# A change to a kernel

A Trainium2 kernel in Tile for eight cores. Each change is traced through the code before it is run; then its result is given, and at the end why.

## The inputs

From the reference program:

~~~python
kernel_name = 'mk_adaln_d1_jaxref_r4_a8c630'
_drawn_inputs = setup_float32
def setup_float32(seed: int=0):
    np.random.seed(seed)
    _w = jnp.asarray
    def _L0_attn_setup():
        import jax, jax.numpy as jnp
        import numpy as np
        B, S, DIM = (2, 512, 256)
        H, DH = (16, 64)
        WIN = 128
        key = jax.random.key(0)
        k1, k2, k3 = jax.random.split(key, 3)
        x = jax.random.normal(k1, (B, S, DIM), dtype=jnp.float32)
        Wqkv = jax.random.normal(k2, (DIM, 3 * H * DH), dtype=jnp.float32) * DIM ** (-0.5)
        Wout = jax.random.normal(k3, (H * DH, DIM), dtype=jnp.float32) * (H * DH) ** (-0.5)
        return {'x': x, 'Wqkv': Wqkv, 'Wout': Wout}
    _L0_attn_in = _L0_attn_setup()
    def _L0_ffn_setup():
        import math
        import jax, jax.numpy as jnp
        import numpy as np
        B, L, D, FF, E, K = (4, 512, 256, 1024, 8, 2)
        CAPACITY_FACTOR = 1.25
        T = B * L
        CAP = math.ceil(CAPACITY_FACTOR * T * K / E)
        key = jax.random.key(0)
        ks = jax.random.split(key, 7)
        return {'h': jax.random.normal(ks[0], (B, L, D), dtype=jnp.float32), 'gate_w': 0.02 * jax.random.normal(ks[1], (E, D), dtype=jnp.float32), 'gate_b': jnp.zeros((E,), dtype=jnp.float32), 'W1': 0.02 * jax.random.normal(ks[2], (E, D, FF), dtype=jnp.float32), 'b1': jnp.zeros((E, FF), dtype=jnp.float32), 'W2': 0.02 * jax.random.normal(ks[3], (E, FF, D), dtype=jnp.float32), 'b2': jnp.zeros((E, D), dtype=jnp.float32)}
    _L0_ffn_in = _L0_ffn_setup()
    _L0_c = _w((lambda *s: np.random.randn(*s).astype(np.float32) * 0.05)(2, 256))
    _L0_wmod = _w((lambda *s: np.random.randn(*s).astype(np.float32) * 0.05)(256, 6 * 256) * 256 ** (-0.5))
    _d = {'L0_attn_x': _L0_attn_in['x'], 'L0_attn_Wqkv': _L0_attn_in['Wqkv'], 'L0_attn_Wout': _L0_attn_in['Wout'], 'L0_ffn_gate_w': _L0_ffn_in['gate_w'], 'L0_ffn_gate_b': _L0_ffn_in['gate_b'], 'L0_ffn_W1': _L0_ffn_in['W1'], 'L0_ffn_b1': _L0_ffn_in['b1'], 'L0_ffn_W2': _L0_ffn_in['W2'], 'L0_ffn_b2': _L0_ffn_in['b2'], 'L0_c': _L0_c, 'L0_wmod': _L0_wmod}
    _x0 = _d['L0_attn_x']
    _d['L0_attn_x'] = jax.random.normal(jax.random.fold_in(jax.random.key(0), 1), (2, 2048, 256), dtype=_x0.dtype)
    del _x0
    return _d
def setup_float32(seed=0):
    import zlib
    import numpy as np
    out = dict(_drawn_inputs(seed))
    spreads = {'L0_ffn_gate_b': (0.0, 0.8), 'L0_ffn_b1': (0.0, 0.8), 'L0_ffn_b2': (0.0, 0.8)}
    factors = {'L0_ffn_gate_w': 5.811, 'L0_ffn_W1': 7.522, 'L0_ffn_W2': 6.024}
    for name, (base, spread) in spreads.items():
        noise = np.random.default_rng([zlib.crc32(name.encode()), seed]).standard_normal(out[name].shape)
        drawn = base * np.exp(spread * noise) if base else spread * noise
        out[name] = jnp.asarray(drawn.astype(out[name].dtype))
    for name, factor in factors.items():
        out[name] = (out[name] * factor).astype(out[name].dtype)
    return out
def setup_inputs():
    return {k: jnp.asarray(v).astype(jnp.bfloat16) for k, v in setup_float32(0).items()}
~~~

## The kernel

This version passes the check below. Parts that the changes do not touch are left out, as marked.

~~~python
from contextlib import ExitStack
import concourse.bass as bass
import concourse.tile as tile
from concourse import mybir
BF = mybir.dt.bfloat16
HF = mybir.dt.float16
F32 = mybir.dt.float32
U32 = mybir.dt.uint32
I32 = mybir.dt.int32
ACTF = mybir.ActivationFunctionType
ALU = mybir.AluOpType
AX = mybir.AxisListType
ENG = mybir.EngineType
# ... lines 14 to 19 left out
def kernel(tc, ins, outs):
# ... lines 21 to 24 left out
    W1, b1, W2, b2 = ins["L0_ffn_W1"], ins["L0_ffn_b1"], ins["L0_ffn_W2"], ins["L0_ffn_b2"]
# ... lines 26 to 30 left out
    with tc.sbuf_pool(name="const", bufs=1) as cp, tc.sbuf_pool(name="work", bufs=2) as wp, \
            ExitStack() as es:
        pools = {}
        def open_psum(**tags):
            if pools:
                pools["es"].close()
            pools["es"] = es.enter_context(ExitStack())
            pools["p"] = pools["es"].enter_context(tc.psum_pool(name="ps%d" % len(tags), bufs=1))
            pools["b"] = tags
        def psum(tag, shape, dt, name):
            return pools["p"].tile(shape, dt, name=name, tag=tag, bufs=pools["b"][tag])
        def ta():
            return "a" if "a" in pools["b"] else "x"
        open_psum(s=2, a=3, acc=1)
        nc.scalar.preload_act_table_set("natural_log_exp_and_others")
        x_sb = cp.tile([128, 5, 256], BF, name="x_sb")
        hs = ((q_s * 4 + 15) % 16) * 128
        nc.sync.dma_start(out=x_sb[:, 1:5, :], in_=x[0, bass.ds(q_s * 512, 512), :].rearrange("(n p) d -> p n d", p=128))
        nc.sync.dma_start(out=x_sb[:, 0, :], in_=x[0, bass.ds(hs, 128), :])
        cT = cp.tile([128, 2], BF, name="cT")
        nc.scalar.dma_start(out=cT[:], in_=c[0, :].rearrange("(k p) -> p k", p=128))
        wmod_sb = cp.tile([128, 2, 1536], BF, name="wmod_sb")
        wmod_r = wmod[:, :].rearrange("(k p) e -> p k e", p=128)
        nc.scalar.dma_start(out=wmod_sb[:, :, 0:512], in_=wmod_r[:, :, 0:512])
        wqkv_sb = cp.tile([128, 2, 3072], BF, name="wqkv_sb")
        for j in (2, 1, 0):
            nc.sync.dma_start(out=wqkv_sb[:, :, j * 1024:(j + 1) * 1024],
                              in_=Wqkv[:, j * 1024:(j + 1) * 1024].rearrange("(k p) e -> p k e", p=128))
        nc.sync.dma_start(out=wmod_sb[:, :, 512:1536], in_=wmod_r[:, :, 512:1536])
        wout_sb = cp.tile([128, 8, 256], BF, name="wout_sb")
        nc.sync.dma_start(out=wout_sb[:], in_=Wout[:, :].rearrange("(k p) e -> p k e", p=128))
        gw8 = cp.tile([8, 256], BF, name="gw8")
        nc.sync.dma_start(out=gw8[:], in_=gate_w[:, :])
        gbias = cp.tile([128, 8], BF, name="gbias")
# ... lines 65 to 72 stand in the diff
            nc.sync.dma_start(out=w1_sb[:, e], in_=W1[e].rearrange("(k p) f -> p k f", p=128))
            nc.sync.dma_start(out=w2_sb[:, e], in_=W2[e].rearrange("(k p) d -> p k d", p=128))
        ones_f = cp.tile([128, 128], F32, name="ones_f")
        nc.gpsimd.memset(ones_f[:], 1.0)
        ident = cp.tile([128, 128], F32, name="ident")
        nc.gpsimd.affine_select(out=ident[:], in_=ones_f[:], compare_op=ALU.is_equal, fill=0.0, base=0,
# ... lines 79 to 81 left out
        ident_b = cp.tile([128, 128], BF, name="ident_b")
        nc.vector.tensor_copy(ident_b[:], ident[:])
        ones_b = cp.tile([128, 128], BF, name="ones_b")
        nc.vector.memset(ones_b[:], 1.0)
        tri_b = cp.tile([128, 128], BF, name="tri_b")
        nc.gpsimd.affine_select(out=tri_b[:], in_=ones_b[:], compare_op=ALU.is_ge, fill=0.0, base=0,
                                pattern=[[1, 128]], channel_multiplier=-1)
        iota8 = cp.tile([128, 8], F32, name="iota8")
        nc.gpsimd.iota(iota8[:], pattern=[[1, 8]], base=0, channel_multiplier=0, allow_small_or_imprecise_dtypes=True)
        iotaS = cp.tile([128, 512], HF, name="iotaS")
        nc.gpsimd.iota(iotaS[:], pattern=[[1, 512]], base=0, channel_multiplier=0, allow_small_or_imprecise_dtypes=True)
        iota1 = cp.tile([128, 256], HF, name="iota1")
        nc.gpsimd.iota(iota1[:], pattern=[[1, 256]], base=1, channel_multiplier=0, allow_small_or_imprecise_dtypes=True)
# ... lines 95 to 119 left out
        scB = cp.tile([128, 2, 128], BF, name="scB")
        nc.vector.tensor_copy(scB[:], sc[:].unsqueeze(2).to_broadcast([128, 2, 128]))
        modT = cp.tile([128, 6, 2], F32, name="modT")
# ... lines 123 to 130 left out
        sa, sb = modT[:, 0, :], modT[:, 3, :]
        ca1 = cp.tile([128, 2], F32, name="ca1")
        cb1 = cp.tile([128, 2], F32, name="cb1")
        nc.vector.tensor_scalar(out=ca1[:], in0=modT[:, 1, :], scalar1=1.0, scalar2=None, op0=ALU.add)
        def gate(out_, in_, shape, name):
            sg = wp.tile(shape, F32, name="sg" + name, bufs=1)
            nc.vector.tensor_scalar(out=sg[:], in0=in_, scalar1=0.0, scalar2=None, op0=ALU.is_ge)
            nc.vector.tensor_scalar(out=sg[:], in0=sg[:], scalar1=2.0, scalar2=-1.0, op0=ALU.mult, op1=ALU.add)
            ab = wp.tile(shape, F32, name="ab" + name, bufs=1)
            nc.vector.tensor_tensor(out=ab[:], in0=in_, in1=sg[:], op=ALU.mult)
            nc.vector.tensor_scalar(out=ab[:], in0=ab[:], scalar1=0.25, scalar2=None, op0=ALU.max)
            nc.vector.tensor_tensor(out=out_, in0=ab[:], in1=sg[:], op=ALU.mult)
        def rows_gate(gi, name):
            gp = psum("a", [128, 512], F32, "gp")
            for k in range(2):
                nc.tensor.matmul(gp[:, 0:256], lhsT=scB[:, k, :], rhs=wmod_sb[:, k, gi * 256:(gi + 1) * 256],
                                 start=(k == 0), stop=(k == 1))
            g = cp.tile([128, 256], F32, name=name)
            gate(g[:], gp[:, 0:256], [128, 256], "r")
            return g
# ... lines 151 to 163 left out
        hT = cp.tile([128, 2, 640], HF, name="hT")
        for i in range(5):
            nc.vector.tensor_scalar(out=h_n[:, i, :], in0=x_sb[:, i, :], scalar1=mv1[:, i, 0:1], scalar2=rs1[:, i:i + 1],
                                    op0=ALU.subtract, op1=ALU.mult)
        for k in range(2):
            tp = psum("a", [128, 1024], HF, "tp")
            for i in range(5):
                nc.tensor.transpose(tp[:, i * 128:(i + 1) * 128], h_n[:, i, k * 128:(k + 1) * 128], ident_h[:])
            if k == 0:
                nc.scalar.activation(out=hT[:, k, :], in_=tp[:, 0:640], func=ACTF.Identity, scale=ca1[:, k:k + 1],
                                     bias=sa[:, k:k + 1])
            else:
                nc.vector.tensor_scalar(out=hT[:, k, :], in0=tp[:, 0:640], scalar1=ca1[:, k:k + 1], scalar2=sa[:, k:k + 1],
                                        op0=ALU.mult, op1=ALU.add)
        qT = cp.tile([128, 8, 512], HF, name="qT", tag="kq")
        kT = cp.tile([128, 8, 640], HF, name="kT")
        v_sb = cp.tile([128, 5, 16, 65], HF, name="v_sb")
        nc.gpsimd.memset(v_sb[:, :, :, 64:65], 1.0)
        nc.gpsimd.tensor_scalar(out=v_sb[:, 0, :, 64:65], in0=v_sb[:, 0, :, 64:65], scalar1=flag[:, 0:1], scalar2=None,
                                op0=ALU.mult)
        def v_half(j, hf):
            ps = psum("a", [128, 512], F32, "vps")
            for k in range(2):
                nc.tensor.matmul(ps[:], lhsT=hT[:, k, j * 128:(j + 1) * 128],
                                 rhs=wqkv_sb[:, k, 2048 + hf * 512:2048 + (hf + 1) * 512], start=(k == 0), stop=(k == 1))
            dst = v_sb[:, j, hf * 8:hf * 8 + 8, 0:64]
            src = ps[:].rearrange("p (h d) -> p h d", d=64)
            if j == 0:
                nc.vector.tensor_scalar(out=dst, in0=src, scalar1=flag[:, 0:1], scalar2=None, op0=ALU.mult)
            elif hf == 0:
# ... lines 194 to 218 stand in the diff
            sgn = 1 if b == 0 else -1
            nc.gpsimd.affine_select(out=msk[:, b, :], in_=ones_f[:], compare_op=ALU.is_ge, fill=0.0,
                                    base=(-1 if b == 0 else 0), pattern=[[-sgn, 128]], channel_multiplier=sgn)
        def attn_scores(hf, p):
            ps = psum("s", [128, 2, 512], F32, "sps")
            for (j, i0, i1, s0) in ((0, 0, 1, 0), (1, 0, 2, 1), (2, 1, 2, 3)):
                for h in range(2):
                    r = slice(h * 64, h * 64 + 64)
                    nc.tensor.matmul(ps[:, h, s0 * 128:(s0 + i1 - i0) * 128],
                                     lhsT=kT[r, p, (2 * hf + j) * 128:(2 * hf + j + 1) * 128],
                                     rhs=qT[r, p, (2 * hf + i0) * 128:(2 * hf + i1) * 128], start=True, stop=True)
            pt = wp.tile([128, 2, 2, 2, 128], HF, name="pt", bufs=4)
            nc.scalar.activation(out=pt[:].rearrange("p a b c d -> p a (b c d)"), in_=ps[:], func=ACTF.Exp, scale=0.125)
            for b in range(2):
                sgn = 1 if b == 0 else -1
                if b == 1 and hf == 1 and p % 2 == 0:
                    m = msk[:, b, :].unsqueeze(1).unsqueeze(1).to_broadcast([128, 2, 2, 128])
                    nc.vector.tensor_tensor(out=pt[:, :, :, b, :], in0=pt[:, :, :, b, :], in1=m, op=ALU.mult)
                else:
                    nc.gpsimd.affine_select(out=pt[:, :, :, b, :], in_=pt[:, :, :, b, :], compare_op=ALU.is_ge, fill=0.0,
                                            base=(-1 if b == 0 else 0), pattern=[[0, 2], [0, 2], [-sgn, 128]],
                                            channel_multiplier=sgn)
            return pt
        def attn_av(hf, p, pt):
            ops = psum("a", [128, 2, 2, 65], F32, "ops")
# ... lines 244 to 248 left out
            rec = rec_all[:, hf, p].unsqueeze(3)
            nc.vector.reciprocal(out=rec, in_=ops[:, :, :, 64:65])
            o = wp.tile([128, 2, 128], HF, name="o", bufs=4)
            nc.vector.tensor_tensor(out=o[:].rearrange("q i (h d) -> q i h d", d=64),
                                    in0=ops[:, :, :, 0:64], in1=rec.to_broadcast([128, 2, 2, 64]), op=ALU.mult)
            return o
        def attn_tr(hf, p, o):
            tp = psum("a", [128, 256], HF, "otp")
            for i in range(2):
                nc.tensor.transpose(tp[:, i * 128:(i + 1) * 128], o[:, i, :], ident_h[:])
            oT = wp.tile([128, 256], HF, name="oT", bufs=4)
            if p % 2 == 0:
                nc.scalar.copy(out=oT[:], in_=tp[:])
# ... lines 262 to 264 left out
        def attn_proj(p, oT, acc):
            for i in range(2):
                nc.tensor.matmul(acc[:, i, :], lhsT=oT[:, i * 128:(i + 1) * 128], rhs=woutg[:, p, :],
                                 start=(p == 0 and i == 0), stop=(p == 7 and i == 1), skip_group_check=True)
# ... lines 269 to 278 stand in the diff
            sbB = wp.tile([128, 2, 128], F32, name="sbB", bufs=1)
            for k in range(2):
                nc.tensor.transpose(ps[:, k * 8:(k + 1) * 8], gw8[:, k * 128:(k + 1) * 128], ident_b[0:8, 0:8])
            nc.vector.tensor_copy(gwTf[:].rearrange("p a b -> p (a b)"), ps[:, 0:16])
            for k in range(2):
                nc.vector.tensor_scalar(out=gwm[:, k, :], in0=gwTf[:, k, :], scalar1=cb1[:, k:k + 1], scalar2=None, op0=ALU.mult)
            nc.vector.tensor_copy(sbB[:], sb.unsqueeze(2).to_broadcast([128, 2, 128]))
            ps2 = psum("a", [128, 512], F32, "cstp")
            for k in range(2):
                nc.tensor.matmul(ps2[:, 0:8], lhsT=sbB[:, k, :], rhs=gwTf[:, k, :], start=(k == 0), stop=(k == 1))
# ... lines 289 to 299 stand in the diff
        lg = cp.tile([128, 4, 8], F32, name="lg")
        def post_x1(hf, acc):
            nc.vector.tensor_tensor(out=x1[:, 2 * hf:2 * hf + 2, :], in0=acc[:], in1=x_sb[:, 1 + 2 * hf:3 + 2 * hf, :], op=ALU.add)
        def post_ln(hf):
            st = wp.tile([128, 2, 6], F32, name="st")
            mv = wp.tile([128, 2, 2], F32, name="mv")
            for i in range(2):
                nc.vector.bn_stats(out=st[:, i, :], in_=x1[:, 2 * hf + i, :])
            for i in range(2):
                nc.vector.bn_aggr(out=mv[:, i, :], in_=st[:, i, :])
            rs2 = rstd(mv[:, :, 1], 2, "rs2")
# ... lines 311 to 317 stand in the diff
                for k in range(2):
                    nc.tensor.transpose(tq[:, (2 * i + k) * 128:(2 * i + k + 1) * 128], h2n[:, 2 * hf + i, k * 128:(k + 1) * 128], ident[:])
            h2T = wp.tile([128, 512], F32, name="h2T", bufs=1)
            nc.scalar.copy(out=h2T[:], in_=tq[:])
            return h2T
        def post_logits(hf, h2T):
            lp = psum(ta(), [128, 512], F32, "lp")
            for i in range(2):
                for k in range(2):
                    nc.tensor.matmul(lp[:, i * 8:i * 8 + 8], lhsT=h2T[:, (2 * i + k) * 128:(2 * i + k + 1) * 128], rhs=gwm[:, k, :],
                                     start=(k == 0), stop=(k == 1))
            nc.vector.tensor_tensor(out=lg[:, 2 * hf:2 * hf + 2, :], in0=lp[:, 0:16].rearrange("p (i e) -> p i e", i=2),
                                    in1=cstB[:].unsqueeze(1).to_broadcast([128, 2, 8]), op=ALU.add)
        m8 = cp.tile([128, 4, 8], F32, name="m8")
        ix = cp.tile([128, 4, 8], U32, name="ix")
        oh = cp.tile([128, 4, 3, 8], BF, name="oh")
        slot = cp.tile([128, 4, 2], F32, name="slot")
        prb = cp.tile([128, 4, 2], F32, name="prb")
        cum = cp.tile([128, 4, 24], F32, name="cum")
        cnt = cp.tile([128, 2, 24], F32, name="cnt")
        nb = [cp.tile([128, 2, 8], I32, name="nb%d" % h) for h in range(2)]
        def routing(hf):
            bl = slice(2 * hf, 2 * hf + 2)
            for i in range(2 * hf, 2 * hf + 2):
                nc.vector.max(out=m8[:, i, :], in_=lg[:, i, :])
                nc.vector.max_index(out=ix[:, i, :], in_max=m8[:, i, :], in_values=lg[:, i, :])
            nc.vector.tensor_tensor(out=oh[:, bl, 0:2, :], in0=ix[:, bl, 0:2].unsqueeze(3).to_broadcast([128, 2, 2, 8]),
                                    in1=iota8[:].unsqueeze(1).unsqueeze(1).to_broadcast([128, 2, 2, 8]), op=ALU.is_equal)
            nc.vector.tensor_tensor(out=oh[:, bl, 2, :], in0=oh[:, bl, 0, :], in1=oh[:, bl, 1, :], op=ALU.add)
            ps = psum(ta(), [128, 512], F32, "cps")
            f = lambda i: oh[:, 2 * hf + i].rearrange("p c e -> p (c e)")
            nc.tensor.matmul(ps[:, 48:72], lhsT=ones_b[:], rhs=f(0), start=True, stop=False)
            nc.tensor.matmul(ps[:, 48:72], lhsT=ones_b[:], rhs=f(1), start=False, stop=True)
            nc.tensor.matmul(ps[:, 0:24], lhsT=tri_b[:], rhs=f(0), start=True, stop=True)
            nc.tensor.matmul(ps[:, 24:48], lhsT=ones_b[:], rhs=f(0), start=True, stop=False)
            nc.tensor.matmul(ps[:, 24:48], lhsT=tri_b[:], rhs=f(1), start=False, stop=True)
            nc.vector.tensor_copy(cnt[:, hf, :], ps[:, 48:72])
            nc.vector.tensor_copy(cum[:, bl, :], ps[:, 0:48].rearrange("p (i f) -> p i f", i=2))
            n_e = cnt[:, hf, 16:24]
            inc = wp.tile([128, 8], F32, name="inc")
            zero8 = wp.tile([128, 8], F32, name="zero8")
            nc.vector.memset(zero8[:], 0.0)
            nc.vector.tensor_tensor_scan(out=inc[:], data0=n_e, data1=zero8[:], initial=0.0, op0=ALU.add, op1=ALU.add)
            nc.vector.tensor_tensor(out=inc[:], in0=inc[:], in1=n_e, op=ALU.subtract)
            nc.vector.tensor_scalar(out=nb[hf][:, 0, :], in0=n_e, scalar1=1.0, scalar2=None, op0=ALU.max)
            nc.vector.tensor_copy(nb[hf][:, 1, :], inc[:])
            sl = wp.tile([128, 2, 8], F32, name="sl")
            nc.vector.tensor_tensor(out=sl[:], in0=cum[:, bl, 16:24], in1=inc[:].unsqueeze(1).to_broadcast([128, 2, 8]), op=ALU.add)
            sl2 = wp.tile([128, 2, 2, 8], F32, name="sl2")
            nc.vector.tensor_tensor(out=sl2[:], in0=sl[:].unsqueeze(2).to_broadcast([128, 2, 2, 8]), in1=oh[:, bl, 0:2, :], op=ALU.mult)
            nc.vector.tensor_reduce(out=slot[:, bl, :], in_=sl2[:], op=ALU.add, axis=AX.X)
            nc.vector.tensor_scalar(out=slot[:, bl, :], in0=slot[:, bl, :], scalar1=-1.0, scalar2=None, op0=ALU.add)
        def probs(hf):
            bl = slice(2 * hf, 2 * hf + 2)
            ex = wp.tile([128, 2, 8], F32, name="ex")
            nc.vector.tensor_tensor(out=ex[:], in0=m8[:, bl, :], in1=m8[:, bl, 0:1].to_broadcast([128, 2, 8]), op=ALU.subtract)
            nc.scalar.activation(out=ex[:], in_=ex[:], func=ACTF.Exp)
            se = wp.tile([128, 2, 1], F32, name="se")
# ... lines 376 to 459 stand in the diff
            cnt2 = cp.tile([128, 16], F32, name="cnt2")
            nc.vector.tensor_tensor(out=cnt2[:], in0=cnt[:, 0, 0:16], in1=cnt[:, 1, 0:16], op=ALU.add)
            with tc.collective(replica_groups=[list(range(8))], shared_outs=[every[:]], sems=1) as cc:
# ... lines 463 to 468 stand in the diff
                                    in1=ltm[:].unsqueeze(1).to_broadcast([128, 16, 8]), op=ALU.mult)
            nc.vector.tensor_reduce(out=base[:], in_=ev2[:], op=ALU.add, axis=AX.X)
            base1 = cp.tile([128, 16], F32, name="base1")
            nc.vector.tensor_tensor(out=base1[:], in0=base[:], in1=cnt[:, 0, 0:16], op=ALU.add)
            pos = cp.tile([128, 4, 16], F32, name="pos")
            for hf, b in ((0, base), (1, base1)):
                bl = slice(2 * hf, 2 * hf + 2)
                nc.vector.tensor_tensor(out=pos[:, bl, :], in0=cum[:, bl, 0:16], in1=b[:].unsqueeze(1).to_broadcast([128, 2, 16]), op=ALU.add)
            nc.vector.tensor_scalar(out=pos[:], in0=pos[:], scalar1=CAP, scalar2=None, op0=ALU.is_le)
# ... lines 478 to 485 stand in the diff
            for i in range(2):
                b = 2 * hf + i
# ... lines 488 to 503 stand in the diff
                yt = psum("x", [128, 2, 256], BF, "ytp")
# ... lines 505 to 520 stand in the diff
        def send(hf, res):
            fin = cp.tile([128, 8, 512], BF, name="fin%d" % hf, tag="wqkv_sb" if hf == 0 else "kq")
            with tc.collective(replica_groups=[list(range(8))], shared_outs=[fin[:]], sems=1) as cc:
                (recv,) = cc.sems
                inc = cc.remote_dma_broadcast_einops(fin[:], res[:].rearrange("p i d -> p (i d)"), remote_sem=recv, repeat="R p f -> S p R f")
                cc.wait_inc(recv, inc, acquire=[fin[:]])
            for i in range(2):
                (nc.sync if i == 0 else nc.scalar).dma_start(out=of[:, :, 2 * hf + i, :], in_=fin[:, :, i * 256:(i + 1) * 256])
# ... lines 529 to 542 stand in the diff
            if 0 <= u < N:
                os_[u] = attn_av(*seq[u], pts.pop(u))
            u = t - 3
            if 0 <= u < N:
                oTs[u] = attn_tr(*seq[u], os_.pop(u))
            u = t - 4
            if 0 <= u < N:
                hf, p = seq[u]
                if p == 0:
                    accs[hf] = psum("acc", [128, 2, 256], F32, "acc")
                attn_proj(p, oTs.pop(u), accs[hf])
# ... lines 554 to 562 stand in the diff
                    nc.vector.tensor_scalar(out=cb1[:], in0=modT[:, 4, :], scalar1=1.0, scalar2=None, op0=ALU.add)
                    ga_b = rows_gate(2, "ga_b")
# ... lines 565 to 599 stand in the diff
~~~

## The check

Each version is built for the chip and then run in the instruction-level simulator with its race detector on. The run must end, and the outputs must be finite and agree with the reference within bounds. A version can fail by a data race, a semaphore race, a deadlock, NaN or inf, wrong values, a read of memory that it has not written, or a refusal by the build. The simulator fills memory that was never written with NaN and refuses most reads of bytes that still belong to an earlier tile. Tile gives a tile its slot at its first write; tiles of one tag take their slots in the order in which the code first writes them, while other ready work may be reordered; a deadlock over slots is found when the kernel is built.

## Change 1, to the kernel above

~~~diff
--- before.py
+++ after.py
@@ -65,8 +65,8 @@
         nc.sync.dma_start(out=gbias[:], in_=gate_b[:].rearrange("(o e) -> o e", o=1).to_broadcast([128, 8]))
         b1n = cp.tile([64, 128], BF, name="b1n")
         nc.sync.dma_start(out=b1n[:], in_=b1[:, :].rearrange("e (f p) -> (e f) p", p=128))
-        b2n = cp.tile([16, 128], BF, name="b2n")
-        nc.sync.dma_start(out=b2n[:], in_=b2[:, :].rearrange("e (k p) -> (e k) p", p=128))
+        b2n = cp.tile([8, 256], BF, name="b2n")
+        nc.sync.dma_start(out=b2n[:], in_=b2[:, :])
         w1_sb = cp.tile([128, 8, 2, 1024], BF, name="w1_sb")
         w2_sb = cp.tile([128, 8, 8, 256], BF, name="w2_sb")
         for e in range(8):
@@ -194,25 +194,19 @@
                 nc.vector.tensor_copy(dst, src)
             else:
                 nc.scalar.copy(out=dst, in_=src)
-        def k_halo(g):
-            ps = psum("a", [128, 512], F32, "khps")
-            for p4 in range(4):
-                p = g * 4 + p4
-                for k in range(2):
-                    nc.tensor.matmul(ps[:, p4 * 128:(p4 + 1) * 128], lhsT=wqkv_sb[:, k, 1024 + p * 128:1024 + (p + 1) * 128],
-                                     rhs=hT[:, k, 0:128], start=(k == 0), stop=(k == 1))
-            nc.vector.tensor_copy(kT[:, g * 4:g * 4 + 4, 0:128], ps[:].rearrange("p (a b) -> p a b", a=4))
-        def qk_pair(p):
+        def qk_pair(hf, p):
+            q0 = 256 * hf
             ps = psum("a", [128, 512], F32, "qps")
             for k in range(2):
-                nc.tensor.matmul(ps[:], lhsT=wqkv_sb[:, k, p * 128:(p + 1) * 128], rhs=hT[:, k, 128:640],
+                nc.tensor.matmul(ps[:, 0:256], lhsT=wqkv_sb[:, k, p * 128:(p + 1) * 128], rhs=hT[:, k, 128 + q0:384 + q0],
                                  start=(k == 0), stop=(k == 1))
-            nc.scalar.copy(out=qT[:, p, :], in_=ps[:])
+            nc.scalar.copy(out=qT[:, p, q0:q0 + 256], in_=ps[:, 0:256])
+            k0, k1 = (0, 384) if hf == 0 else (384, 640)
             ps = psum("a", [128, 512], F32, "kps")
             for k in range(2):
-                nc.tensor.matmul(ps[:], lhsT=wqkv_sb[:, k, 1024 + p * 128:1024 + (p + 1) * 128], rhs=hT[:, k, 128:640],
+                nc.tensor.matmul(ps[:, 0:k1 - k0], lhsT=wqkv_sb[:, k, 1024 + p * 128:1024 + (p + 1) * 128], rhs=hT[:, k, k0:k1],
                                  start=(k == 0), stop=(k == 1))
-            nc.vector.tensor_copy(kT[:, p, 128:640], ps[:])
+            nc.vector.tensor_copy(kT[:, p, k0:k1], ps[:, 0:k1 - k0])
         rec_all = cp.tile([128, 2, 8, 2, 2], F32, name="rec_all")
         msk = cp.tile([128, 2, 128], HF, name="msk")
         for b in range(2):
@@ -269,10 +263,21 @@
         gwm = cp.tile([128, 2, 8], F32, name="gwm")
         cstB = cp.tile([128, 8], F32, name="cstB")
         b1f = cp.tile([128, 8, 8], F32, name="b1f")
-        b2f = cp.tile([128, 8, 2], F32, name="b2f")
-        gbT = cp.tile([128, 2], F32, name="gbT")
-        b2g = cp.tile([128, 8, 2], F32, name="b2g")
+        b2g = cp.tile([8, 256], BF, name="b2g")
         woutg = cp.tile([128, 8, 256], HF, name="woutg")
+        cbR = cp.tile([128, 256], F32, name="cbR")
+        sbR = cp.tile([128, 256], F32, name="sbR")
+        def prep_rows():
+            gp = psum("a", [128, 512], F32, "gp")
+            for j, gi in enumerate((4, 3)):
+                for k in range(2):
+                    nc.tensor.matmul(gp[:, j * 256:j * 256 + 256], lhsT=scB[:, k, :], rhs=wmod_sb[:, k, gi * 256:(gi + 1) * 256],
+                                     start=(k == 0), stop=(k == 1))
+            nc.vector.tensor_scalar(out=cbR[:], in0=gp[:, 0:256], scalar1=1.0, scalar2=None, op0=ALU.add)
+            nc.vector.tensor_copy(sbR[:], gp[:, 256:512])
+            gb = rows_gate(5, "gb_b")
+            nc.vector.tensor_tensor(out=b2g[:], in0=b2n[:], in1=gb[0:8, :], op=ALU.mult)
+            return gb
         def prep_gate():
             ps = psum("a", [128, 512], BF, "gwp")
             gwTf = wp.tile([128, 2, 8], F32, name="gwTf", bufs=1)
@@ -289,11 +294,7 @@
             nc.vector.tensor_tensor(out=cstB[:], in0=ps2[:, 0:8], in1=gbias[:], op=ALU.add)
             ps3 = psum("a", [128, 512], BF, "bp")
             nc.tensor.transpose(ps3[:, 0:64], b1n[:], ident_b[0:64, 0:64])
-            nc.tensor.transpose(ps3[:, 64:80], b2n[:], ident_b[0:16, 0:16])
             nc.vector.tensor_copy(b1f[:].rearrange("p a b -> p (a b)"), ps3[:, 0:64])
-            nc.vector.tensor_copy(b2f[:].rearrange("p a b -> p (a b)"), ps3[:, 64:80])
-            gate(gbT[:], modT[:, 5, :], [128, 2], "t")
-            nc.vector.tensor_tensor(out=b2g[:], in0=b2f[:], in1=gbT[:].unsqueeze(1).to_broadcast([128, 8, 2]), op=ALU.mult)
         x1 = cp.tile([128, 4, 256], F32, name="x1")
         h2n = cp.tile([128, 4, 256], F32, name="h2n")
         h2b = cp.tile([128, 4, 256], BF, name="h2b")
@@ -311,7 +312,10 @@
             for i in range(2):
                 nc.vector.tensor_scalar(out=h2n[:, 2 * hf + i, :], in0=x1[:, 2 * hf + i, :], scalar1=mv[:, i, 0:1],
                                         scalar2=rs2[:, i:i + 1], op0=ALU.subtract, op1=ALU.mult)
-            nc.gpsimd.tensor_copy(h2b[:, 2 * hf:2 * hf + 2, :], h2n[:, 2 * hf:2 * hf + 2, :])
+            bl = slice(2 * hf, 2 * hf + 2)
+            hm_ = wp.tile([128, 2, 256], F32, name="hmod", bufs=1)
+            nc.gpsimd.tensor_tensor(out=hm_[:], in0=h2n[:, bl, :], in1=cbR[:].unsqueeze(1).to_broadcast([128, 2, 256]), op=ALU.mult)
+            nc.gpsimd.tensor_tensor(out=h2b[:, bl, :], in0=hm_[:], in1=sbR[:].unsqueeze(1).to_broadcast([128, 2, 256]), op=ALU.add)
         def post_tr(hf):
             tq = psum(ta(), [128, 512], F32, "tq")
             for i in range(2):
@@ -376,84 +380,107 @@
             nc.vector.tensor_reduce(out=se[:], in_=ex[:], op=ALU.add, axis=AX.X)
             nc.vector.reciprocal(out=se[:], in_=se[:])
             nc.vector.tensor_tensor(out=prb[:, bl, :], in0=ex[:, :, 0:2], in1=se[:].to_broadcast([128, 2, 2]), op=ALU.mult)
-        ybT = [[cp.tile([128, 768], BF, name="ybT%d%d" % (h, k)) for k in range(2)] for h in range(2)]
-        yps = {}
-        def ffn_psum():
-            open_psum(x=3, h=3, y0=1, y1=1)
-            for k in range(2):
-                yps[k] = psum("y%d" % k, [128, 256], F32, "y%d" % k)
-                nc.vector.memset(yps[k][:], 0.0)
-        def experts(hf):
-            posr = wp.tile([128, 2, 8], F32, name="posr")
-            nc.vector.tensor_tensor(out=posr[:], in0=cum[:, 2 * hf:2 * hf + 2, 16:24], in1=oh[:, 2 * hf:2 * hf + 2, 2, :], op=ALU.mult)
-            why = "the counts and bases of 256 tokens, clamped on DVE"
-            engs = {"pe": (nc.tensor, ENG.PE), "act": (nc.scalar, ENG.Activation), "dve": (nc.vector, ENG.DVE)}
-            ns = {key: nc.values_load_multi_w_load_instructions(nb[hf][0:1, 0, :], engines=[et], min_val=1, max_val=256,
+        ybT = [cp.tile([128, 2, 768], BF, name="ybT%d" % h) for h in range(2)]
+        ytiles = []
+        engs = {"pe": (nc.tensor, ENG.PE), "act": (nc.scalar, ENG.Activation), "dve": (nc.vector, ENG.DVE)}
+        one_i = cp.tile([1, 2], I32, name="one_i")
+        nc.vector.memset(one_i[:], 1)
+        nc.vector.memset(one_i[:, 1:2], 256)
+        why = "constants, or counts and bases of 256 tokens"
+        consts = {key: nc.values_load_multi_w_load_instructions(one_i[0:1, :], engines=[et], min_val=1, max_val=256,
                                                                 skip_runtime_bounds_check_because=why)[1]
                   for key, (_, et) in engs.items()}
-            _, bact = nc.values_load_multi_w_load_instructions(nb[hf][0:1, 1, :], engines=[ENG.Activation], min_val=0, max_val=512,
-                                                               skip_runtime_bounds_check_because=why)
-            shp = {key: {} for key in engs}
-            def shapes(e):
-                for key, (eng, _) in engs.items():
-                    shp[key][e] = eng.shape_register(hf * 8 + e)
-                    eng.move_shape([shp[key][e]], [[(1, ns[key][e])]])
-            def gather(e):
-                shapes(e)
-                spe, sact, sdve = shp["pe"][e], shp["act"][e], shp["dve"][e]
-                ohe = []
+        def ffn_psum():
+            open_psum(x=2, h=4, y0=1, y1=1)
+            for j in range(2):
+                y = psum("y%d" % j, [128, 2, 256], F32, "y%d" % j)
+                nc.vector.memset(y[:], 0.0)
+                ytiles.append(y)
+        class Experts:
+            def __init__(self, hf):
+                self.hf = hf
+                self.shp = {}
+                self.ohe, self.xg, self.hm = {}, {}, {}
+            def load(self):
+                hf = self.hf
+                self.posr = wp.tile([128, 2, 8], F32, name="posr")
+                nc.vector.tensor_tensor(out=self.posr[:], in0=cum[:, 2 * hf:2 * hf + 2, 16:24], in1=oh[:, 2 * hf:2 * hf + 2, 2, :], op=ALU.mult)
+                ld = lambda r, et, lo, hi: nc.values_load_multi_w_load_instructions(
+                    nb[hf][0:1, r, :], engines=[et], min_val=lo, max_val=hi, skip_runtime_bounds_check_because=why)[1]
+                self.ns = {key: ld(0, engs[key][1], 1, 256) for key in ("dve", "pe", "act")}
+                self.base = ld(1, ENG.Activation, 0, 512)
+            def pick(self, e):
+                for key in ("dve", "pe", "act"):
+                    eng = engs[key][0]
+                    one, step = consts[key]
+                    n = self.ns[key][e]
+                    r = (e % 3) * 2
+                    self.shp[key, e] = eng.shape_register(r)
+                    if key == "dve":
+                        self.shp["dve2", e] = eng.shape_register(r + 1)
+                        eng.move_shape([self.shp[key, e], self.shp["dve2", e]], [[(one, n)], [(step, 2), (one, n)]])
+                    else:
+                        eng.move_shape([self.shp[key, e]], [[(one, n)]])
+                sdve = self.shp["dve", e]
+                self.ohe[e] = []
                 for i in range(2):
                     o = wp.tile([128, 256], BF, name="ohe%d" % i, bufs=3)
                     nc.vector.tensor_scalar(out=o[:].shape_from_register(sdve), in0=iota1[:].shape_from_register(sdve),
-                                            scalar1=posr[:, i, e:e + 1], scalar2=None, op0=ALU.is_equal)
-                    ohe.append(o)
-                xg = []
+                                            scalar1=self.posr[:, i, e:e + 1], scalar2=None, op0=ALU.is_equal)
+                    self.ohe[e].append(o)
+            def gather(self, e):
+                hf, spe = self.hf, self.shp["pe", e]
+                ps = psum("x", [128, 2, 256], F32, "xps")
+                ohe = self.ohe.pop(e)
                 for k in range(2):
-                    ps = psum("x", [128, 256], F32, "xps")
                     for i in range(2):
-                        nc.tensor.matmul(ps[:].shape_from_register(spe), lhsT=h2b[:, 2 * hf + i, k * 128:(k + 1) * 128],
+                        nc.tensor.matmul(ps[:, k, :].shape_from_register(spe), lhsT=h2b[:, 2 * hf + i, k * 128:(k + 1) * 128],
                                          rhs=ohe[i][:].shape_from_register(spe), start=(i == 0), stop=(i == 1))
-                    xk = wp.tile([128, 256], BF, name="xg%d" % k, bufs=2)
-                    nc.vector.tensor_scalar(out=xk[:].shape_from_register(sdve), in0=ps[:].shape_from_register(sdve),
-                                            scalar1=cb1[:, k:k + 1], scalar2=sb[:, k:k + 1], op0=ALU.mult, op1=ALU.add)
-                    xg.append(xk)
-                return xg
-            def mm1(e, xg):
-                spe, sact, sdve = shp["pe"][e], shp["act"][e], shp["dve"][e]
-                hm = []
+                xg = wp.tile([128, 2, 256], BF, name="xg", bufs=3)
+                s2 = self.shp["dve2", e]
+                nc.vector.tensor_copy(xg[:].shape_from_register(s2), ps[:].shape_from_register(s2))
+                self.xg[e] = xg
+            def mm1(self, e):
+                spe, sact, sdve = self.shp["pe", e], self.shp["act", e], self.shp["dve", e]
+                xg = self.xg.pop(e)
+                self.hm[e] = []
                 for f in range(8):
                     o = psum("h", [128, 256], F32, "hps")
                     for k in range(2):
                         nc.tensor.matmul(o[:].shape_from_register(spe), lhsT=w1_sb[:, e, k, f * 128:(f + 1) * 128],
-                                         rhs=xg[k][:].shape_from_register(spe), start=(k == 0), stop=(k == 1))
+                                         rhs=xg[:, k, :].shape_from_register(spe), start=(k == 0), stop=(k == 1))
                     m = wp.tile([128, 256], BF, name="hm%d" % f, bufs=2)
-                    if f in (0, 3, 6):
+                    if f % 2 == 0:
                         nc.scalar.activation(out=m[:].shape_from_register(sact), in_=o[:].shape_from_register(sact),
                                              func=ACTF.Relu, bias=b1f[:, e, f:f + 1])
                     else:
                         nc.vector.tensor_scalar(out=m[:].shape_from_register(sdve), in0=o[:].shape_from_register(sdve),
                                                 scalar1=b1f[:, e, f:f + 1], scalar2=0.0, op0=ALU.add, op1=ALU.max)
-                    hm.append(m)
-                return hm
-            def mm2(e, hm):
-                spe = shp["pe"][e]
+                    self.hm[e].append(m)
+            def mm2(self, e):
+                spe = self.shp["pe", e]
+                hm = self.hm.pop(e)
+                y = ytiles[e % 2]
                 for k in range(2):
-                    yp = yps[k]
                     for f in range(8):
-                        nc.tensor.matmul(yp[:].shape_from_register(spe), lhsT=w2_sb[:, e, f, k * 128:(k + 1) * 128],
+                        nc.tensor.matmul(y[:, k, :].shape_from_register(spe), lhsT=w2_sb[:, e, f, k * 128:(k + 1) * 128],
                                          rhs=hm[f][:].shape_from_register(spe), start=(f == 0), stop=(f == 7))
-                    nc.scalar.activation(out=ybT[hf][k][:, bass.ds(bact[e], 256)], in_=yp[:], func=ACTF.Identity,
-                                         scale=gbT[:, k:k + 1], bias=b2g[:, e, k:k + 1])
-            xg = gather(0)
-            hm_prev = None
-            for e in range(8):
-                nxt = gather(e + 1) if e < 7 else None
-                hm = mm1(e, xg)
-                if hm_prev is not None:
-                    mm2(e - 1, hm_prev)
-                xg, hm_prev = nxt, hm
-                yield
-            mm2(7, hm_prev)
+                nc.scalar.copy(out=ybT[self.hf][:, :, bass.ds(self.base[e], 256)], in_=y[:])
+            def start(self):
+                self.load()
+                self.pick(0)
+                self.pick(1)
+                self.gather(0)
+            def step(self, e):
+                if e + 2 < 8:
+                    self.pick(e + 2)
+                if e + 1 < 8:
+                    self.gather(e + 1)
+                self.mm1(e)
+                if e > 0:
+                    self.mm2(e - 1)
+            def finish(self):
+                self.mm2(7)
         every = cp.tile([128, 8, 16], F32, name="every")
         cw = cp.tile([128, 4, 2], F32, name="cw")
         def exchange_counts():
@@ -463,6 +490,8 @@
                 (recv,) = cc.sems
                 inc = cc.remote_dma_broadcast_einops(every[:], cnt2[:], remote_sem=recv, repeat="R p f -> S p R f")
                 cc.wait_inc(recv, inc, acquire=[every[:]])
+        wsum = cp.tile([128, 4, 8], BF, name="wsum")
+        def keep_weights():
             base = cp.tile([128, 16], F32, name="base")
             ev2 = cp.tile([128, 16, 8], F32, name="ev2")
             nc.vector.tensor_tensor(out=ev2[:], in0=every[:].rearrange("p r f -> p f r"),
@@ -478,8 +507,12 @@
             nc.vector.tensor_tensor(out=pos[:], in0=pos[:], in1=oh[:, :, 0:2, :].rearrange("p i c e -> p i (c e)"), op=ALU.mult)
             nc.vector.tensor_reduce(out=cw[:], in_=pos[:].rearrange("p i (c e) -> p i c e", c=2), op=ALU.add, axis=AX.X)
             nc.vector.tensor_tensor(out=cw[:], in0=cw[:], in1=prb[:], op=ALU.mult)
+            ws = wp.tile([128, 4, 2, 8], F32, name="ws", bufs=1)
+            nc.vector.tensor_tensor(out=ws[:], in0=oh[:, :, 0:2, :], in1=cw[:].unsqueeze(3).to_broadcast([128, 4, 2, 8]), op=ALU.mult)
+            nc.vector.tensor_tensor(out=wsum[:], in0=ws[:, :, 0, :], in1=ws[:, :, 1, :], op=ALU.add)
         res = cp.tile([128, 4, 256], BF, name="res")
         ohT = [cp.tile([128, 4, 256], BF, name="ohT%d" % h) for h in range(2)]
+        wsT = [cp.tile([8, 256], BF, name="wsT%d" % h) for h in range(2)]
         def weights(hf):
             ohs = wp.tile([128, 2, 512], BF, name="ohw", bufs=1)
             oht = wp.tile([128, 2, 512], BF, name="ohw2", bufs=1)
@@ -488,16 +521,19 @@
                 nc.vector.tensor_scalar(out=ohs[:, i, :], in0=iotaS[:], scalar1=slot[:, b, 0:1], scalar2=cw[:, b, 0:1], op0=ALU.is_equal, op1=ALU.mult)
                 nc.vector.tensor_scalar(out=oht[:, i, :], in0=iotaS[:], scalar1=slot[:, b, 1:2], scalar2=cw[:, b, 1:2], op0=ALU.is_equal, op1=ALU.mult)
                 nc.vector.tensor_tensor(out=ohs[:, i, :], in0=ohs[:, i, :], in1=oht[:, i, :], op=ALU.add)
+            return ohs
+        def weights_tr(hf, ohs):
             for j in range(2):
                 wps = psum("x", [128, 2, 256], BF, "wps")
                 for s in range(2):
                     for i in range(2):
                         q = 2 * j + s
                         nc.tensor.transpose(wps[:, s, i * 128:(i + 1) * 128], ohs[:, i, q * 128:(q + 1) * 128], ident_b[:])
-                if j == 0:
-                    nc.scalar.copy(out=ohT[hf][:, 0:2, :], in_=wps[:])
-                else:
-                    nc.vector.tensor_copy(ohT[hf][:, 2:4, :], wps[:])
+                nc.scalar.copy(out=ohT[hf][:, 2 * j:2 * j + 2, :], in_=wps[:])
+            wps = psum("x", [8, 256], BF, "wps8")
+            for i in range(2):
+                nc.tensor.transpose(wps[:, i * 128:(i + 1) * 128], wsum[:, 2 * hf + i, :], ident_b[:])
+            nc.vector.tensor_copy(wsT[hf][:], wps[:])
         def combine(hf):
             yb = wp.tile([128, 4, 256], BF, name="yb", bufs=1)
             for j in range(2):
@@ -505,16 +541,14 @@
                 for s in range(2):
                     for k in range(2):
                         q = 2 * j + s
-                        nc.tensor.transpose(yt[:, s, k * 128:(k + 1) * 128], ybT[hf][k][:, q * 128:(q + 1) * 128], ident_b[:])
-                if j == 0:
-                    nc.scalar.copy(out=yb[:, 0:2, :], in_=yt[:])
-                else:
-                    nc.vector.tensor_copy(yb[:, 2:4, :], yt[:])
+                        nc.tensor.transpose(yt[:, s, k * 128:(k + 1) * 128], ybT[hf][:, k, q * 128:(q + 1) * 128], ident_b[:])
+                nc.vector.tensor_tensor(out=yb[:, 2 * j:2 * j + 2, :], in0=yt[:], in1=gb_b[:].unsqueeze(1).to_broadcast([128, 2, 256]), op=ALU.mult)
             res = wp.tile([128, 2, 256], BF, name="res%d" % hf, bufs=1)
             for i in range(2):
-                ps = psum("x", [128, 256], F32, "fps")
+                ps = psum("h", [128, 256], F32, "fps")
+                nc.tensor.matmul(ps[:], lhsT=wsT[hf][:, i * 128:(i + 1) * 128], rhs=b2g[:], start=True, stop=False)
                 for s in range(4):
-                    nc.tensor.matmul(ps[:], lhsT=ohT[hf][:, s, i * 128:(i + 1) * 128], rhs=yb[:, s, :], start=(s == 0), stop=(s == 3))
+                    nc.tensor.matmul(ps[:], lhsT=ohT[hf][:, s, i * 128:(i + 1) * 128], rhs=yb[:, s, :], start=False, stop=(s == 3))
                 nc.vector.tensor_tensor(out=res[:, i, :], in0=ps[:], in1=x1[:, 2 * hf + i, :], op=ALU.add)
             return res
         of = out[:, :, :].rearrange("b s d -> (b s) d").rearrange("(r i p) d -> p r i d", r=8, p=128)
@@ -529,14 +563,12 @@
         for j in range(3):
             for h in range(2):
                 v_half(j, h)
-        for g in range(2):
-            k_halo(g)
         seq = [(hf, p) for hf in range(2) for p in range(8)]
         pts, os_, oTs, accs = {}, {}, {}, {}
         N = len(seq)
         def at(t):
-            if t + 1 < 8:
-                qk_pair(t + 1)
+            if t + 1 < N:
+                qk_pair(*seq[t + 1])
             if t < N:
                 pts[t] = attn_scores(*seq[t])
             u = t - 2
@@ -554,9 +586,9 @@
                 if p == 7:
                     post_x1(hf, accs[hf])
                     post_ln(hf)
-        h2T = None
+        ex0, ex1 = Experts(0), Experts(1)
         with tc.manual_schedule(engines={ENG.PE}):
-            qk_pair(0)
+            qk_pair(0, 0)
             for t in range(N + 4):
                 if t == 1:
                     mod_cols(4, 12)
@@ -565,35 +597,50 @@
                     for q in range(2):
                         nc.gpsimd.tensor_tensor(out=woutg[:, 4 * q:4 * q + 4, :], in0=wout_sb[:, 4 * q:4 * q + 4, :],
                                                 in1=ga_b[:].unsqueeze(1).to_broadcast([128, 4, 256]), op=ALU.mult)
-                if t == 3:
+                if t == 2:
                     prep_gate()
+                    gb_b = prep_rows()
                 if 4 <= t < 8:
                     v_half(3 + (t - 4) // 2, t % 2)
                 at(t)
+                if t == 13:
+                    h2T = post_tr(0)
                 if t == 14:
-                    h2T = post_tr(0)
-                if t == 16:
                     post_logits(0, h2T)
                     routing(0)
         ffn_psum()
-        g0 = experts(0)
-        next(g0)
-        h2T = post_tr(1)
-        next(g0)
-        post_logits(1, h2T)
-        routing(1)
-        probs(0)
-        probs(1)
-        exchange_counts()
-        for _ in g0:
-            pass
-        weights(0)
-        g1 = experts(1)
-        next(g1)
-        res0 = combine(0)
-        send(0, res0)
-        for j, _ in enumerate(g1):
-            if j == 2:
-                weights(1)
-        res1 = combine(1)
+        with tc.manual_schedule(engines={ENG.PE, ENG.DVE, ENG.Activation}):
+            ex0.start()
+            for e in range(8):
+                ex0.step(e)
+                if e == 0:
+                    h2T = post_tr(1)
+                if e == 1:
+                    post_logits(1, h2T)
+                    routing(1)
+                if e == 2:
+                    probs(0)
+                    probs(1)
+                    exchange_counts()
+            ex1.load()
+            ex0.finish()
+            ex1.pick(0)
+            ex1.pick(1)
+            ex1.gather(0)
+            for e in range(8):
+                ex1.step(e)
+                if e == 0:
+                    keep_weights()
+                    w0 = weights(0)
+                if e == 1:
+                    weights_tr(0, w0)
+                if e == 2:
+                    res0 = combine(0)
+                    send(0, res0)
+                if e == 3:
+                    w1 = weights(1)
+                if e == 4:
+                    weights_tr(1, w1)
+            ex1.finish()
+            res1 = combine(1)
         send(1, res1)
~~~

### Trace

1. The diff, hunk by hunk.
- `b2n` becomes `[8, 256]`, loaded from `b2[:, :]`.
- `k_halo` goes. `qk_pair(hf, p)` writes half ranges of `qT` and `kT`, PSUM tag `a`.
- `b2f` and `gbT` go. `b2g` becomes `[8, 256]` BF. New `cbR`, `sbR`, and `prep_rows` (tag `a`).
- `prep_gate` loses the `b2n` transpose.
- `post_ln` makes `h2b` with two GpSimd ops through `hmod`.
- The generator becomes the class `Experts`: shape registers `(e % 3) * 2` and the next one, PSUM x=2, h=4, y0=1, y1=1, tags `ohe`, `xg`, `hm`, and `ybT` as `[128, 2, 768]`.
- `exchange_counts` is split, giving `keep_weights`. New `wsum`, `wsT`, `weights_tr`; `combine` adds a bias matmul.
- The driver reorders, with PE, DVE and Activation under a manual schedule.

2. Does `kT` lose its halo? For hf=0, `k0, k1 = (0, 384)`; for hf=1, `(384, 640)`. `attn_scores(0, p)` reads key blocks 0..2, columns 0:384. `attn_scores(1, p)` reads blocks 2..4, columns 256:640; 256:384 came from hf=0. Queries are 0:256 and 256:512, written from `hT` 128:384 and 384:640. `at(t)` calls `qk_pair(*seq[t + 1])`, so trip 0 writes pair 1, trip 7 writes (1, 0), and trip 15 writes none. Everything is written before use.

3. Are `prep_rows` and the bias legal? Two groups share bank `gp`, columns 0:256 then 256:512. The second `start` clears bits, not data, and the first group has ended. `gb[0:8, :]` and `b2n` both start at partition 0. `cbR` and `sbR` are written at t=2 and first read at t=11, when hf=0, p=7 reaches `post_ln`. GpSimd's new operands are all in SBUF. This closes.

4. Does phase 2 fit in PSUM? `xps` is 2*256*4 = 2048 bytes, one bank; `y0` and `y1` are one bank each; 2+4+1+1 = 8 banks. In `gather`, k=1's `start` clears the bank's bits after k=0 has ended. In `mm2`, k=0 and k=1 share a bank in sequence in the same way. No two open groups share a bank.

5. Which shape registers are live at once? `pick(e)` takes `r = (e % 3) * 2` and does `move_shape` on `eng.shape_register(r)`, per engine. The earlier code gave every expert its own index, `hf * 8 + e`. Now `step(e)` runs `pick(e + 2)`, `gather(e + 1)`, `mm1(e)`, `mm2(e - 1)`.

First trips: `start` picks 0 and 1 (registers 0 and 2). `step(0)` picks 2 (register 4), gathers 1 and runs `mm1(0)`; there is no `mm2`. `step(1)` runs `pick(3)`: 3 % 3 = 0, so register 0 on PE now holds `n[3]`. `gather(2)` uses register 4 and `mm1(1)` register 2, both right. Then `mm2(0)` uses `self.shp["pe", 0]`, which is register 0 and holds `n[3]`.

6. Could something restore it? The Python entry `self.shp["pe", 0]` still names index 0, and `move_shape` has been issued on PE before the matmuls of `mm2(0)`. The block is `manual_schedule(engines={ENG.PE, ENG.DVE, ENG.Activation})`, so PE keeps the written order. No printed line writes register 0 between `pick(3)` and `mm2(0)`. Dependency tracking cannot swap them, because the written order already puts the move first.

Middle trip: `step(4)` picks 6 (register 0) before `mm2(3)`, which also uses register 0, so `mm2(3)` runs with `n[6]`. `step(5)` picks 7 (register 2) before `mm2(4)`, register 2. `step(6)` and `step(7)` pick nothing, so `mm2(5)` and `mm2(6)` are right, and `finish` is right for 7 because `ex1.pick(1)` comes after it. Thus experts 0 to 4 run their second matmul with the count of the expert three later, in both halves.

7. Are the other engines hit? The DVE and Activation registers of e-1 are last used in `mm1(e - 1)`, one step earlier. `dve2` is last used in `gather(e - 1)`. They are free when `pick(e + 2)` writes them. Only PE's register reaches into `mm2`.

8. What does a wrong count do? Counts come from routing 256 tokens twice over 8 experts, around 64 and different from expert to expert and core to core. Take `n[3] > n[0]`: `mm1(0)` wrote `hm` only in columns 0:n[0], and `mm2(0)` reads columns 0:n[3] of `hm[f]`. Tag `hm%d` has bufs=2, and experts 0 and 1 are the first tiles in their two slots, so those columns were never written: NaN goes into the matmul and into `y`. The Activation copy then moves all 256 columns to `ybT`. From expert 2 on, the extra columns hold the bytes of the tile two experts earlier, as far as that tile was written.

Take `n[3] < n[0]`: columns n[3]:n[0] of `y` keep the memset's 0.0, or later the data of expert e-2's slot, and tokens in those columns get wrong outputs.

9. Would the NaN be hidden again? Expert e writes 256 columns at `base[e]`, and expert e+1 overwrites from `base[e] + n[e]`. The surplus columns are therefore replaced in `ybT` before `combine`. NaN still occurs on the way, in `y` and in the copy. The short case is not replaced and remains wrong in the result. With five affected experts, two halves and eight cores, both signs of the difference are expected.

10. Slots under the manual order. `ohe` bufs=3: `pick(3)` needs the slot of `ohe` 0, released by `gather(0)` in `start`. `hm` bufs=2: `mm1(2)` needs `mm2(0)`, issued in `step(1)`. `x`=2: each tile is consumed by instructions written right after it. `ohw` bufs=1: `weights(1)` at e=3 follows `weights_tr(0, w0)` at e=1. No cycle appears.

11. Tail: `wsum` is written in `keep_weights` at e=0 and transposed at e=1; `wsT` `[8, 256]` meets `b2g` `[8, 256]` with K=8; `combine(0)` at e=2 follows `ex0.finish()`. `fps` opens with the bias matmul and adds four more. `send(0, res0)` is reached by every core in the same order. These close.

12. Weighing. The register clash is certain on every schedule. Its first effect is `mm2(0)` or `mm2(1)` reading never-written `hm` columns, filled with NaN, on some core where the later count is larger. Wrong finite values and reads of an older tile's bytes follow from the same cause and rank behind it. The forecast is a failure, most likely reported as NaN on the way, with wrong values or a stale read as the alternatives.

Verdict before the run: it produces NaN or inf (chance of passing: 4 in 100).

### Result

The version read memory that it had not written, or went out of bounds.

~~~text
concourse.bass_interp.WorkerFailure: Worker process crashed during simulation: 1 (exit code 1), 2 (exit code 1), 3 (exit code 1), 4 (exit code 1), 5 (exit code 1), 6 (exit code 1), 7 (exit code 1), 8 (exit code 1)
Worker 1 raised RuntimeError: Attempt to read data for sbuf tensor hm0_1257 (id: 156) accessed memory that's partially uninitialized
(The other workers' errors are in this exception's `raised`, and on stderr.)
~~~

## Trying a fix

Step 5 found it: `mm2(e - 1)` runs after `pick(e + 2)` reused its PE shape register. The partly unwritten `hm0_1257`, reported by worker 1, fits step 8's longer read. Four register pairs separate these two experts; their indices stay at most 7, within the old 16.

~~~diff
--- before.py
+++ after.py
@@ -415,5 +415,5 @@
                     one, step = consts[key]
                     n = self.ns[key][e]
-                    r = (e % 3) * 2
+                    r = (e % 4) * 2
                     self.shp[key, e] = eng.shape_register(r)
                     if key == "dve":
~~~

During `step(e)` the experts e-1 to e+2 are live, and four residues keep their registers apart. `ex1.pick(0)` and `ex1.pick(1)` follow `ex0.finish()`, so the halves do not clash. No buffer or order changes. The copy through `dve2`, the bias matmul and the final sends have not been shown to pass yet; a fault hidden there is the remaining risk, and it is judged small. Chance of passing: 82 in 100.

The patched version passed the check.

The patched version passed the check; it was not run on a chip. The patch cures the fault: expert e+2 no longer refills the register that expert e-1 still needs. It gives up no overlap and no part of the change, only two more register indices, 6 and 7. The printed code shows no other place to mend. The pass also answers the forecast's doubt about `dve2`, the bias matmul and the sends.

## Why change 1 failed

The rule comes from the code's own order: a shape register may be refilled only after its last user has been issued, and on PE that user is `mm2`, the last call of `step(e)`. The first kernel was protected by `hf * 8 + e`, one index per expert and half.

A chip would be harmed by the same order (not run): where the later count is smaller, `mm2` skips columns that hold real tokens, and `ybT` receives what `y` held there, the memset's 0.0 or an earlier expert's columns.

The trace in hindsight. The trace had the right cause, but not the kind of failure: NaN was ranked first, and the checker refused the read. Steps 5 and 6 decided it.

Step 8, "NaN goes into the matmul", is false for this run: the operand read was refused before a product was formed. Step 12, "most likely reported as NaN on the way", falls with it. Step 9's "NaN still occurs on the way, in `y` and in the copy" is false for the same reason.

The recount in step 6 holds: `mm2(0)` to `mm2(4)` are hit, and 5 to 7 are not. The failing run does not show the short case of step 8, since it did not reach its outputs. The patched version passed with the modulus alone changed, so the check found no second fault behind this one.

To carry over. When a software pipeline recycles shape registers modulo a small number, list, within one step, the newest index written and the oldest index still read after that write on each engine; the modulus must exceed their distance, here 3 on PE.
